# A change to a kernel

A Trainium2 kernel in raw Bass. Each change is traced through the code before it is run; then its result is given, and at the end why.

## The inputs

The reference program's inputs, by name, type and shape:

~~~text
L0_attn_x: float32 [4, 512, 128]
L0_attn_w_qkv: float32 [384, 128]
L0_attn_b_qkv: float32 [384]
L0_attn_w_out: float32 [128, 128]
L0_attn_b_out: float32 [128]
L0_ffn_Wg: float32 [128, 8]
L0_ffn_W1: float32 [8, 128, 256]
L0_ffn_b1: float32 [8, 256]
L0_ffn_W2: float32 [8, 256, 128]
L0_ffn_b2: float32 [8, 128]
L0_c: float32 [4, 128]
L0_wmod: float32 [128, 768]
L1_attn_Wq: float32 [128, 128]
L1_attn_Wk: float32 [128, 128]
L1_attn_Wv: float32 [128, 128]
L1_attn_Wo: float32 [128, 128]
L1_attn_bo: float32 [128]
L1_attn_betas: float32 [1, 4, 1, 1]
L1_attn_mem: float32 [4, 32, 32]
L1_attn_z: float32 [4, 32, 1]
L1_ffn_Wqkv: float32 [6, 128, 3072]
L1_ffn_q_scale: float32 [6, 64]
L1_ffn_k_scale: float32 [6, 64]
L1_ffn_Wo: float32 [6, 1024, 128]
L1_ffn_ln_g: float32 [6, 128]
L1_ffn_ln_b: float32 [6, 128]
L1_ffn_W1: float32 [6, 128, 682]
L1_ffn_b1: float32 [6, 682]
L1_ffn_W2: float32 [6, 341, 128]
L1_ffn_b2: float32 [6, 128]
L1_c: float32 [4, 128]
L1_wmod: float32 [128, 768]
~~~

## The kernel

This version passes the check below. Parts that the changes do not touch are left out, as marked.

~~~python
import math
from contextlib import ExitStack
import numpy as np
import concourse.bass as bass
from concourse import mybir
F32 = mybir.dt.float32
F32R = mybir.dt.float32r
BF16 = mybir.dt.bfloat16
ALU = mybir.AluOpType
ACT = mybir.ActivationFunctionType
AX = mybir.AxisListType
P = 128
# ... lines 13 to 20 left out
DEPTH, HL, DL, WIN = 6, 16, 64, 32
INNER = HL * DL
PAIRS = HL // 2
# ... lines 24 to 27 left out
G = P // GW
# ... lines 29 to 31 left out
def shape_constants():
# ... lines 33 to 39 left out
    i = (p % WIN)[:, None]
    j = np.arange(2 * WIN)[None, :]
    ok = (i <= j) & (j <= i + WIN)
    first = ok & ~((p[:, None] < WIN) & (j < WIN))
    wmask = np.stack([np.where(ok, 0.0, BIG), np.where(first, 0.0, BIG)], 1).astype(f)
    half = np.arange(0, DL, 2, dtype=f)
    inv_freq = f(1.0) / f(10000.0) ** (half / f(DL))
# ... lines 47 to 49 left out
    base = (half + f(0.4 * DL)) / f(1.4 * DL)
    power = (t - S // 2) / f(WIN // 2)
    sc = base[None, :] ** power[:, None]
    sc = np.concatenate([sc, sc], -1)
    sign = np.where(np.arange(DL) < DL // 2, -1.0, 1.0).astype(f)
# ... lines 55 to 57 left out
    rot = rot.reshape(4, T, P, DL).transpose(2, 0, 1, 3).astype(f)
# ... lines 59 to 63 left out
class Chain:
    def __init__(self, eng, sem, base=0):
        self.eng, self.sem, self.base, self.n = eng, sem, base, 0
    def do(self, ins):
        self.mark(ins)
        self.settle()
    def mark(self, ins):
        ins.then_inc(self.sem, 1)
# ... lines 72 to 80 left out
def build(nc, ins, out):
    ctx = ExitStack()
    with ctx:
        def sb(name, shape, dt=F32):
            return ctx.enter_context(nc.sbuf_tensor(name, shape, dt))
        def here():
            return (nc.sbuf_base + 31) // 32 * 32
        def sem(name):
            return ctx.enter_context(nc.semaphore(name))
# ... lines 90 to 94 left out
        wmask = sb("wmask", [P, 2, 2 * WIN])
        rot = sb("rot", [P, 4, T, DL])
# ... lines 97 to 122 left out
        wo = sb("wo", [P, PAIRS, P])
# ... lines 124 to 126 left out
        qks = sb("qks", [P, 2, DEPTH + 1, DL])
        lcol = sb("lcol", [P, DEPTH, 9])
        rtab = sb("rtab", [P, 4, T, DL])
# ... lines 130 to 183 left out
        setup.at = pt_at
# ... lines 185 to 221 left out
        kT = a.take(PAIRS, WIN + S)
        Tm = a.take(HL, 2 * WIN)
        E0 = a.take(HL, 2 * WIN)
# ... lines 225 to 227 left out
        PT = a.take(PAIRS, P)
# ... lines 229 to 231 left out
        V2 = slab[:, 0:G * INNER].rearrange("p (b w f) -> p b w f", b=2, w=G)
        Ex = (E0, slab[:, G * INNER:(G + 1) * INNER].rearrange("p (h k) -> p h k", k=2 * WIN))
# ... lines 234 to 238 left out
        oo = ctx.enter_context(nc.psum_tensor("oo", [P, 2, S], F32))
# ... lines 240 to 242 left out
        AUX = oo[:, 1]
# ... lines 244 to 247 left out
        ld_q, ld_k, ld_v, ld_wo, ld_ff = sem("ld_q"), sem("ld_k"), sem("ld_v"), sem("ld_wo"), sem("ld_ff")
# ... lines 249 to 299 left out
        NORM_AT = {n_: i for i, n_ in enumerate(NORMS)}
        ENTERED = {n_: i for i, n_ in enumerate(n_ for n_ in NORMS if n_[0] != "A")}
        NORM_BANKS = {n_: (sc[:, 1], oo[:, 1]) for n_ in NORMS}
        for b_ in range(B):
            NORM_BANKS["A", b_] = (None, AUX)
            NORM_BANKS["D", b_] = (oo[:, 0], oo[:, 1])
# ... lines 306 to 308 left out
        NORM_BANKS["C", 3] = (oo[:, 0], oo[:, 1])
        LN_COLS = {"A": (CA, SA), "B": (CB, SB), "C": (6 + CA, 6 + SA), "D": (6 + CB, 6 + SB)}
        FFB = (oo, tr, oo)
        WOB = (sc[:, 0], oo[:, 1])
        LD_W = (ld_q, ld_k, ld_v)
        LNB_BANKS = (oo[:, 0], tr[:, 0])
        def wait(eng, s_, v_):
            if v_ > 0:
                eng.wait_ge(s_, v_)
        block = ctx.enter_context(nc.Block())
        N_CONST = []
        NB = DEPTH * B
        NTILE = NB * T
        class Slot:
            def __init__(self, l, b, t):
                self.l, self.b, self.t = l, b, t
                self.n = l * B + b
                self.g = self.n * T + t
                self.later = l > 0
                self.m1 = self.n - 1 if self.n >= 1 else None
                self.m2 = self.n - 2 if self.n >= 2 else None
                self.y0, self.y1 = b * S, (b - 1) % B * S
                self.ahead = None if b == B - 1 and l == DEPTH - 1 else (b + 1) % B * S
        def run_slots(slot):
            for l in range(DEPTH):
                for b in range(B):
                    for t in range(T):
                        slot(Slot(l, b, t))
        TX, TA, TZ, MY, MZ = NTILE - 3, NTILE - 2, NTILE - 1, NB - 2, NB - 1
        LAST_FF = {MY: (pj, tr, pj), MZ: (pj, sc, oo)}
        LAST_DOWN = {MY: tr[:, 0], MZ: tr[:, 1]}
        LAST_TURN = (sc[:, 1], sc[:, 0], tr[:, 0], pj[:, 0])
        @block.sync
        def _(sp):
            def load(dst, src, late=0):
                sp.dma_start(dst, src, allow_slow_non_contiguous=True).then_inc((ld_const, ld_mid, ld_late)[late], 16)
                N_CONST.append(late)
            x_v = ins["L0_attn_x"].rearrange("b (t p) k -> b p t k", p=P)
            def load_x(b):
                sp.dma_start(rows(b), x_v[b]).then_inc(ld_x[b], 16)
            load(ident[:, :], ins["ident"])
            load_x(0)
            for k in range(2):
                load(cT[:, k, :], ins[f"L{k}_c"].rearrange("b k -> k b"))
            for k in range(2):
                load(wmod[:, k, :], ins[f"L{k}_wmod"])
            load(wnat[:, 0:3, :], ins["L0_attn_w_qkv"].rearrange("(a n) k -> n a k", a=3))
            for k, n in enumerate(("L0_attn_w_out", "L1_attn_Wq", "L1_attn_Wk", "L1_attn_Wv", "L1_attn_Wo")):
                load(wnat[:, 3 + k, :], ins[n])
            load(beta[:, 0, :], ins["L1_attn_betas"].rearrange("a h b c -> (a h b c)").partition_broadcast(P))
            sp.wait_ge(zeroed, 1)
            for j in range(2):
                for c in range(3):
                    load(bst[c * GW:(c + 1) * GW, 0, j, :],
                         ins["L0_attn_b_qkv"][j * P:(j + 1) * P].rearrange("(g r) -> r g", g=G), 1)
            load(bv[:, :], ins["L0_attn_b_qkv"][2 * P:3 * P].partition_broadcast(P), 1)
            load(bout[:, 0:1], ins["L0_attn_b_out"].unsqueeze(1), 1)
            load(bout[:, 1:2], ins["L1_attn_bo"].unsqueeze(1), 1)
            load(hm[:, :], ins["hm"], 1)
            load(alibi, ins["alibi"], 1)
            for b in range(1, B):
                load_x(b)
            load(wg[:, :], ins["L0_ffn_Wg"], 2)
            load(mw1, ins["L0_ffn_W1"].rearrange("e k h -> k e h"), 2)
            load(mw2, ins["L0_ffn_W2"].rearrange("e (c k) n -> k e c n", c=2), 2)
            for c in range(2):
                load(mb1[:, :, c], ins["L0_ffn_b1"][:, c * P:(c + 1) * P].rearrange("e k -> k e"), 2)
            load(mb2[:, :], ins["L0_ffn_b2"], 2)
            load(rev[:, :, :], ins["rev"], 2)
            load(causal, ins["causal"], 2)
            sp.wait_ge(zeroed, 3)
            for h in range(H1):
                load(memz[h * D1:(h + 1) * D1, h * D1:(h + 1) * D1], ins["L1_attn_mem"][h], 2)
                load(memz[h * D1:(h + 1) * D1, P + h:P + h + 1], ins["L1_attn_z"][h], 2)
            load(wmask[:, :, :], ins["wmask"], 2)
            load(rot[:, :, :, :], ins["rot"], 2)
            load(qks[:, 0, 0:DEPTH, :], ins["L1_ffn_q_scale"].partition_broadcast(P), 2)
            load(qks[:, 1, 0:DEPTH, :], ins["L1_ffn_k_scale"].partition_broadcast(P), 2)
            for k, n in enumerate(("L1_ffn_ln_g", "L1_ffn_ln_b", "L1_ffn_b2")):
                load(lcol[:, :, k], ins[n].rearrange("l k -> k l"), 2)
            for k, (o, n) in enumerate(CH):
# ... lines 390 to 396 stand in the diff
                             ins["L1_ffn_Wqkv"][l:l + 1, :, k * INNER:(k + 1) * INNER]
# ... lines 398 to 405 stand in the diff
                             ).then_inc(ld_ff, 16)
                for k, (o, n) in enumerate(CH):
                    sp.dma_start(w2[0:n, k, :],
                                 ins["L1_ffn_W2"][l:l + 1, o:o + n, :].rearrange("a k n -> (a k) n")
                                 ).then_inc(ld_ff, 16)
            def windows(g, t):
                sp.wait_ge(v_cp, g * 2 + 2)
                wait(sp, o_mm, g - 1)
                for u in range(2):
                    f = slice(u * S, (u + 1) * S)
                    for w in range(1, G):
                        sp.dma_start(V2[u * DL:(u + 1) * DL, t % 2, w, :],
                                     Vt[(w - 1) * WIN:(w + 1) * WIN, t, f]).then_inc(v2_in[t % 2], 16)
                    sp.dma_start(V2[u * DL + WIN:(u + 1) * DL, t % 2, 0, :], Vt[0:WIN, t, f]
                                 ).then_inc(v2_in[t % 2], 16)
                    if t > 0:
                        sp.dma_start(V2[u * DL:u * DL + WIN, t % 2, 0, :], Vt[P - WIN:P, t - 1, f]
                                     ).then_inc(v2_in[t % 2], 16)
            def slot(s_):
                l, b, t, g = s_.l, s_.b, s_.t, s_.g
                if s_.later and b == 0 and t == 0:
                    qkv_weights(l, 2)
                layer_end = s_.ahead is not None and b == B - 1 and t == T - 1
                if layer_end:
                    qkv_weights(l + 1, 0)
                if g >= 1:
                    windows(g - 1, (t - 1) % T)
                if s_.later and b == 0 and t == 3:
                    wo_weights(l)
                if s_.later and b == 1 and t == 2:
                    ff_weights(l)
                if layer_end:
                    qkv_weights(l + 1, 1)
            def gate_spread(b):
                sp.wait_ge(s_ev, b + 1)
                sp.dma_start(gate_mem[b], sT[0:NE, :]).then_inc(gate_out, 16)
                if b == 0:
                    sp.wait_ge(pv_done, B * H0 // 4)
                if b >= 2:
                    sp.wait_ge(m_sc, (b - 1) * NE)
                sp.wait_ge(gate_out, b * 16 + 16)
                for n in range(TURNED, NE):
                    sp.dma_start(gate_rows[:, b % 2, n - TURNED, :], gate_mem[b, n].partition_broadcast(P)
                                 ).then_inc(gate_in[n], 16)
            for b in range(B):
                gate_spread(b)
            sp.wait_ge(scores, B * H0 * T + 3 * H1 * T)
            for k in range(3):
                sp.dma_start(wqkv[:, k, :], ins["L1_ffn_Wqkv"][0, :, k * INNER:(k + 1) * INNER]
                             ).then_inc(LD_W[k], 16)
            sp.wait_ge(pv_done, B // 2 * 10)
            wo_weights(0)
            ff_weights(0)
            sp.wait_ge(zeroed, 8)
            run_slots(slot)
            windows(TZ, T - 1)
            out_v = out.rearrange("b (t p) k -> b p t k", p=P)
            for b in range(B):
                sp.wait_ge(f_cp, b + 1)
                sp.dma_start(out_v[b], fout[:, b, :].rearrange("p (t k) -> p t k", k=P)).then_inc(st_out, 16)
            sp.wait_ge(st_out, 16 * B)
        n_const, n_mid, n_late = (16 * N_CONST.count(k) for k in range(3))
        def places(k):
            return (H0, H1)[k], k * B * H0, k * B * H0 * T, k * B * H0 // 4
        def made(k, b):
            return (k * B + b) * 2 * G
        @block.tensor
        def _(pe):
            def mm(o, l, r, start=True, stop=True, **k):
                return nc.tensor.matmul(o, l, r, start=start, stop=stop, **k)
            def tp(o, i):
                return nc.tensor.transpose(o, i, ident[0:i.shape[0], 0:i.shape[0]])
            def norm_in(sems, bank, src):
                for t in range(T):
                    last = tp(bank[:, t * P:(t + 1) * P], src[:, t * P:(t + 1) * P])
                last.then_inc(sems[0], 1)
            def norm_back(sems, bank, k):
                pe.wait_ge(sems[3], k + 1)
                for t in range(T):
                    last = tp(bank[:, t * P:(t + 1) * P], xn[:, t, :])
# ... lines 486 to 504 left out
            for k in range(2):
                for j in range(6):
                    last = mm(pj[:, 0, (6 * k + j) * B:(6 * k + j + 1) * B],
# ... lines 508 to 511 left out
            def stack(k, b, i, bank):
                mm(bank, wst[:, k, i % 2, i // 2, :], H(b)).then_inc(st_mm, 1)
            def value_rows(k, b, bank):
                for t in range(T):
                    last = mm(bank[:, t * P:(t + 1) * P], H(b)[:, t * P:(t + 1) * P], wT[:, 4 * k + 2, :])
# ... lines 517 to 525 left out
            def mem_query(b, bank):
                mm(bank, wT[:, 4, :], H(b)).then_inc(qk_mm, 1)
            def memory(b, banks):
                pe.wait_ge(elu_s, b + 1)
                for t in range(T):
                    last = mm(banks[t // 2][:, (t % 2) * (P + H1):(t % 2 + 1) * (P + H1)],
# ... lines 532 to 541 left out
            def out_project(k, b, bank):
                pe.wait_ge(of_ev, k * B + b + 1)
                mm(bank, wT[:, 4 * k + 3, :], OS[b % 2]).then_inc(prj, 1)
            def group_out(k, g):
                gb = places(k)[3]
                pe.wait_ge(o_copied, gb + g + 1)
                for t in range(T):
                    last = tp(oo[:, 0, t * P:(t + 1) * P], OTs[:, t * P:(t + 1) * P])
# ... lines 550 to 560 left out
            def weigh(k, g, i, lo, hi):
                nh = places(k)[0]
                for j in range(lo, hi):
                    for r in range(4):
                        h, q = 4 * g + r, slice(32 * r, 32 * r + 32)
                        last = mm(oo[q, 0, i * P:(i + 1) * P], VH[(h // nh + k) % 2][:, j, h % nh, :],
                                  PTh[:, h % PTR, BLK[i] + j, :], start=(j == 0), stop=(j == i),
                                  skip_group_check=True)
                if j == T - 1:
                    last.then_inc(pv_done, 1)
            def heads(k, h0, h1, each):
                nh, hb, sbs, gb = places(k)
                for h in range(h0, h1 + 2):
# ... lines 574 to 579 left out
                    for i in range(T):
                        if h < h1:
# ... lines 582 to 586 left out
                            mm(SBANK[n % 3][:, 0:(i + 1) * P], q_[:, i * P:(i + 1) * P],
# ... lines 588 to 612 left out
            def first_layer(h):
# ... lines 614 to 616 left out
                if b < B - 1:
# ... lines 618 to 629 left out
                    for f, i in enumerate(FILL.get(r, ())):
# ... lines 631 to 634 left out
                        stack(0, b + 1, i, oo[:, 0] if f else AUX)
                    if r == 12:
                        pe.wait_ge(o_tok, h // 4 - 1)
                        value_rows(0, b + 1, oo[:, 0])
# ... lines 639 to 656 left out
            def logits(b, bank):
                for t in range(T):
                    last = mm(bank[:, t * NE:(t + 1) * NE], H(b)[:, t * P:(t + 1) * P], wg[:, :])
                last.then_inc(lg_mm, 1)
            def up(j):
                b, n = divmod(j, NE)
                for c in range(2):
                    if j >= 1:
                        pe.wait_ge(m_relu, j * 2 - 1 + c)
                    mm(pj[:, c], mw1[:, n, c * P:(c + 1) * P], H(b)).then_inc(m_h, 1)
# ... lines 667 to 676 left out
            def down(j):
                b, n = divmod(j, NE)
                if n == 0:
# ... lines 680 to 684 left out
                    mm(oo[:, 0], mb2[:, :], sT[0:NE, :], stop=False)
                pe.wait_ge(m_sc, j + 1)
                for c in range(2):
                    last = mm(oo[:, 0], mw2[:, n, c, :], hsc[:, j % 2, c, :], start=False,
                              stop=(n == NE - 1 and c == 1))
                last.then_inc(m_y, 1)
            def beside(b, n):
# ... lines 692 to 707 left out
                if b >= 2:
# ... lines 709 to 711 left out
                    if n == 3:
                        memory(b - 2, (sc[:, 1], oo[:, 1]))
# ... lines 714 to 745 left out
            def second_layer():
# ... lines 747 to 769 left out
                out_turn(1, 1, oo[:, 0])
# ... lines 771 to 774 left out
                out_project(1, 1, oo[:, 0])
# ... lines 776 to 784 left out
                    if h == 8:
                        ln_back_("D", 0)
                    if h == 9:
                        pe.wait_ge(x_add, 2 * B + 2)
                        ln_in_("D", 1)
                    if h == 11:
                        pe.wait_ge(y_in, 2)
                        ln_back_("D", 1)
                    if h == 16:
                        pe.wait_ge(y_in, 3)
                        out_turn(1, 2, AUX)
                    if h == 17:
                        out_project(1, 2, AUX)
                heads(1, 8, 16, ending)
                group_out(1, 3)
                for u in range(2):
                    mm(sc[:, u], ident[:, :], YT[:, 0:S])
            def crossing(g, at):
                if (g, at) == (0, 1):
                    out_turn(1, 3, tr[:, 0])
                    pe.wait_ge(x_add, 2 * B + 3)
                    pe.wait_ge(o_tok, B * H0 // 4 + 4)
                    ln_in_("D", 2)
                if (g, at) == (0, 2):
                    out_project(1, 3, tr[:, 1])
                if (g, at) == (1, 1):
                    ln_back_("D", 2)
                    pe.wait_ge(x_add, 2 * B + 4)
                    ln_in_("D", 3)
                if (g, at) == (2, 1):
                    pe.wait_ge(y_in, 4)
                    ln_back_("D", 3)
            normed("A", 0)
            stack_banks(0, 0, 0, 4)
            pe.wait_ge(x_in, 1)
            value_rows(0, 0, sc[:, 0])
            stack_banks(0, 0, 4, 8)
            heads(0, 0, B * H0, into_experts)
            experts()
            second_layer()
            def project(g, t, c):
                if c < 2:
                    wait(pe, v_cp, g * 2 - 1 + c)
                else:
                    pe.wait_ge(rot_ev, g * 4 + c - 1)
                x_, w_ = slice(t * P, (t + 1) * P), slice(c % 2 * S, (c % 2 + 1) * S)
                k = c // 2
                mm(pj[:, c % 2], xs_hi[:, x_], w_hi[k][:, w_], stop=False)
                mm(pj[:, c % 2], xs_hi[:, x_], w_lo[:, k, w_], start=False, stop=False)
                mm(pj[:, c % 2], xs_lo[:, x_], w_hi[k][:, w_], start=False).then_inc(pj_mm, 1)
            def turn(g, t, j):
                pe.wait_ge(qk_rdy, g * 2 + j // 2 + 1)
                for u in range(4):
                    pr = 4 * (j % 2) + u
                    last = tp(tr[:, j % 2, u * P:(u + 1) * P], ra[:, t % 2, j // 2, pr * P:(pr + 1) * P])
                last.then_inc(qk_tr, 1)
            def turn_probs(g, j):
                pe.wait_ge(en_ok, g + 1)
                for u in range(4):
                    pr = 4 * j + u
                    last = tp(tr[:, j, u * P:(u + 1) * P], Ex[g % 2][:, 2 * pr:2 * pr + 2, :])
                last.then_inc(e_tr, 1)
            def window_scores(g, t, i):
                pe.wait_ge(qk_cp, g * 4 + 3 + i)
                if i == 0:
                    pe.wait_ge(masked, g + 1)
                for pr in range(4 * i, 4 * i + 4):
                    for u in range(2):
                        d = slice(u * DL, (u + 1) * DL)
                        for w in range(G):
                            last = mm(sc[w * WIN:(w + 1) * WIN, u, pr * 2 * WIN:(pr + 1) * 2 * WIN],
                                      qT[d, pr, w * WIN:(w + 1) * WIN],
                                      kT[d, pr, t * P + w * WIN:t * P + (w + 2) * WIN],
                                      start=False, stop=True, skip_group_check=True)
                if i == 1:
                    last.then_inc(sc_mm, 1)
            def values(g, i):
                n, t = divmod(g, T)
                if i == 0:
                    pe.wait_ge(pt_cp, g * 2 + 2)
# ... lines 865 to 878 stand in the diff
                o, w = CH[k]
                mm(bank[0:w, 0], w1[:, DI + o:DI + o + w], hB)
                mm(bank[0:w, 1], w1[:, o:o + w], hB).then_inc(w1_mm, 1)
            def slot(s_):
                l, b, t, n, g = s_.l, s_.b, s_.t, s_.n, s_.g
                m1, m2 = s_.m1, s_.m2
                def turn_q():
                    for j in range(2):
                        if g >= 2:
                            pe.wait_ge(qk_cp, (g - 2) * 4 + 3 + j)
                        if t == 1 and m2 is not None and j == 0:
                            pe.wait_ge(lnb_out, m2 + 1)
                        if t == 2 and m2 is not None:
                            pe.wait_ge(ff_ev, m2 * FFC + 2)
                        turn(g - 1, t - 1, j)
                def turn_k():
                    for j in range(2):
                        if g >= 3:
                            pe.wait_ge(pt_cp, (g - 3) * 2 + j + 1)
                        else:
                            pe.wait_ge(qk_cp, (g - 1) * 4 + j + 1)
                        turn(g - 1, t - 1, 2 + j)
                def probs():
                    for j in range(2):
                        pe.wait_ge(qk_cp, (g - 1) * 4 + j + 1)
                        turn_probs(g - 3, j)
                def banks_free():
                    if g == 3:
                        pe.wait_ge(y_in, B + 1)
                    if t == 0 and m2 is not None:
                        pe.wait_ge(lnb_norm, m2 + 1)
                    if t == 1 and m2 is not None:
                        pe.wait_ge(ff_ev, m2 * FFC + 1)
                    if t == 2 and m2 is not None:
                        pe.wait_ge(y_ff, m2 + 2)
                    if t == 3 and m1 is not None:
                        pe.wait_ge(y_att, m1 * 2 + 2)
                def wo_half(m, i):
                    pe.wait_ge(o_cp, (m * T + 2 + 2 * i) * 2)
                    half = slice(i * (S // 2), (i + 1) * (S // 2))
                    for p_ in range(PAIRS):
                        last = mm(WOB[i][:, half], wo[:, p_, :], oT[:, p_, half], start=(p_ == 0),
                                  stop=(p_ == PAIRS - 1))
                    if i == 0:
                        last = mm(sc[:, 0, S // 2:S], w_hi[0][:, 0:P], xs_hi[:, 0:S // 2], start=False,
                                  skip_group_check=True)
                    last.then_inc(wo_mm, 1)
                def ff_down(m):
                    pe.wait_ge(ff_ev, m * FFC + 3)
                    for k, (o, w) in enumerate(CH):
                        last = mm(oo[:, 0], w2[0:w, k, :], fa[0:w, k, :], start=(k == 0), stop=(k == FFC - 1))
                    last.then_inc(w2_mm, 1)
                if b == 0 and t == 0:
                    pe.wait_ge(wl_ok[0], l + 1)
                if t < 2:
                    pe.wait_ge(xs_l, n * 2 + t + 1)
                project(g, t, 0)
                project(g, t, 1)
                if g > 0:
                    crossing(g, 1)
                if t == 1 and m2 is not None:
                    pe.wait_ge(o_cp, (g - 3) * 2)
                    pe.wait_ge(lnb_out, m2 + 1)
                    if b == 2:
                        pe.wait_ge(ld_ff, l * 64 + 64)
                    ff_up(m2, 0, FFB[0])
                if t == 3 and m1 is not None:
                    wo_half(m1, 1)
                if g >= 1:
# ... lines 948 to 954 stand in the diff
                    pe.wait_ge(o_cp, (g - 3) * 2)
                    ff_down(m2)
                if b == 0 and t == 0:
                    pe.wait_ge(wl_ok[1], l + 1)
                project(g, t, 2)
                if g == 0:
                    crossing(g, 1)
                if g >= 3:
                    probs()
                project(g, t, 3)
                crossing(g, 2)
                if g >= 3:
                    banks_free()
                    values(g - 3, 0)
                if g >= 1:
                    turn_k()
                if g >= 3:
                    values(g - 3, 1)
                if t == 0 and m2 is not None:
                    pe.wait_ge(qk_cp, (g - 1) * 4 + 3)
                    norm_back(LNB, LNB_BANKS[1], m2)
                if b == 0 and t == 0:
                    pe.wait_ge(wl_ok[2], l + 1)
                project(g, t, 4)
                if g == 1:
                    pe.wait_ge(zeroed, 10)
                if g >= 1:
                    window_scores(g - 1, (t - 1) % T, 0)
                if t == 1 and m2 is not None:
                    pe.wait_ge(qk_cp, g * 4)
                    ff_up(m2, 1, FFB[1])
                if t == 3 and m1 is not None:
                    pe.wait_ge(xs_f, m1 + 1)
                    pe.wait_ge(o_cp, (g - 2) * 2)
                    norm_in(LNB, LNB_BANKS[0], xsF)
                project(g, t, 5)
                if t == 1 and m2 is not None:
                    pe.wait_ge(o_cp, (g - 2) * 2)
                    pe.wait_ge(ff_ev, m2 * FFC + 1)
                    ff_up(m2, 2, FFB[2])
                if g >= 1:
                    window_scores(g - 1, (t - 1) % T, 1)
            def final(b):
                pe.wait_ge(x_fin, b + 1)
                for t in range(T):
                    last = tp(LAST_TURN[b][:, t * P:(t + 1) * P], fin[:, b, t * P:(t + 1) * P])
                last.then_inc(f_tr, 1)
            def last_out_project(i):
                half = slice(i * (S // 2), (i + 1) * (S // 2))
                for p_ in range(PAIRS):
                    last = mm(WOB[i][:, half], wo[:, p_, :], oT[:, p_, half], start=(p_ == 0),
                              stop=(p_ == PAIRS - 1))
                last.then_inc(wo_mm, 1)
            def last_down(m):
                for k, (o, w) in enumerate(CH):
                    pe.wait_ge(ff_ev, m * FFC + max(k, 1) + 1)
                    last = mm(LAST_DOWN[m], w2[0:w, k, :], fa[0:w, k, :], start=(k == 0), stop=(k == FFC - 1))
                last.then_inc(w2_mm, 1)
            def drain():
                for j in range(2):
                    pe.wait_ge(qk_cp, (TZ - 1) * 4 + 3 + j)
                    turn(TZ, T - 1, j)
                for j in range(2):
                    pe.wait_ge(qk_cp, TZ * 4 + j + 1)
                    turn_probs(TX, j)
                pe.wait_ge(lnb_norm, MY + 1)
                values(TX, 0)
                for j in range(2):
                    pe.wait_ge(pt_cp, TX * 2 + j + 1)
                    turn(TZ, T - 1, 2 + j)
                values(TX, 1)
                pe.wait_ge(qk_cp, TZ * 4 + 3)
                norm_back(LNB, LNB_BANKS[1], MY)
                window_scores(TZ, T - 1, 0)
                window_scores(TZ, T - 1, 1)
                pe.wait_ge(lnb_out, MY + 1)
                for j in range(2):
                    turn_probs(TA, j)
                pe.wait_ge(v_cp, TZ * 2 + 2)
                ff_up(MY, 0, LAST_FF[MY][0])
# ... lines 1035 to 1054 left out
                norm_in(LNB, oo[:, 0], xsF)
# ... lines 1056 to 1066 left out
        def _(ve):
# ... lines 1068 to 1144 left out
            def low(k, b, i, bank):
                g_, j = i // 2, i % 2
                q = slice((j + 1) * GW, (j + 2) * GW)
# ... lines 1148 to 1204 left out
            def group_out(k, g):
# ... lines 1206 to 1208 left out
                s_ = slice(4 * g % (2 * H0), 4 * g % (2 * H0) + 4)
                ve.wait_ge(o_tr, gb + g + 1)
                o = OT(k, b).rearrange("p t (h d) -> p t h d", d=d)[:, :, gl:gl + 4, :]
                i_ = oo[:, 0].rearrange("p (t h d) -> p t h d", t=T, d=PADH)
# ... lines 1213 to 1256 left out
            def first_layer(h):
# ... lines 1258 to 1260 left out
                if b < B - 1:
# ... lines 1262 to 1264 left out
                    for f, i in enumerate(FILL.get(r, ())):
                        low(0, b + 1, i, oo[:, 0] if f else AUX)
                    if r == 12:
                        value_rows(0, b + 1, oo[:, 0])
# ... lines 1269 to 1315 left out
            def add_experts(b):
                ve.wait_ge(m_y, (b + 1) * NE)
                ch.do(v.tensor_scalar(tmp[:, :], oo[:, 0], modT[:, b, GB:GB + 1], None, ALU.mult))
                v.tensor_tensor(X(b), X(b), tmp[:, :], ALU.add).then_inc(x_add, 1)
            def experts():
                for j in range(NE * B):
# ... lines 1322 to 1345 left out
                    if b >= 2:
# ... lines 1347 to 1350 left out
                        if n == 3:
                            memory(b - 2, (sc[:, 1], oo[:, 1]))
# ... lines 1353 to 1369 left out
            def second_layer():
# ... lines 1371 to 1389 left out
                add_out(1, 1, oo[:, 0])
# ... lines 1391 to 1423 left out
            def table_rows(l, dst):
                for k in range(2):
                    qv = qks[:, k, l:l + 1, :]
                    v.tensor_tensor(dst[:, 2 * k], rot[:, 2 * k], qv.broadcast_to([P, T, DL]), ALU.mult)
                    for u in range(2):
                        h_ = slice(u * DL // 2, (u + 1) * DL // 2)
                        o_ = slice((1 - u) * DL // 2, (2 - u) * DL // 2)
                        last = v.tensor_tensor(dst[:, 2 * k + 1, :, h_], rot[:, 2 * k + 1, :, h_],
                                               qks[:, k, l:l + 1, o_].broadcast_to([P, T, DL // 2]),
# ... lines 1433 to 1441 left out
            def rotate(g, t, c):
# ... lines 1443 to 1445 left out
                src = pj[:, c % 2].rearrange("p (h u d) -> p h u d", u=2, d=DL // 2)
                tc_ = rtab[:, 2 * k, t, :].rearrange("p (u d) -> p u d", u=2)
                ts_ = rtab[:, 2 * k + 1, t, :].rearrange("p (u d) -> p u d", u=2)
                wide = [P, PAIRS, 2, DL // 2]
                co = slice(hf * S, (hf + 1) * S)
                v.tensor_tensor(ra[:, t % 2, k, co].rearrange("p (h u d) -> p h u d", u=2, d=DL // 2), src,
                                tc_.unsqueeze(1).broadcast_to(wide), ALU.mult)
                v.tensor_tensor(rb[:, k, co].rearrange("p (h u d) -> p h u d", u=2, d=DL // 2),
                                src[:, :, ::-1, :], ts_.unsqueeze(1).broadcast_to(wide), ALU.mult
                                ).then_inc(rot_ev, 1)
            def lengths(g, c):
                k, hf = c // 2, c % 2
                v.tensor_reduce(ss[:, k, hf * PAIRS:(hf + 1) * PAIRS, 0],
                                sq[:, c % 2].rearrange("p (h d) -> p h d", d=DL), AX.X, ALU.add
# ... lines 1460 to 1464 left out
            def soft1(g):
                ve.wait_ge(sc_mm, g + 1)
                s_v = sc[:, :, :].rearrange("p u (a b) -> p (u a) b", b=2 * WIN)
                v.tensor_reduce(mx, s_v, AX.X, ALU.max).then_inc(mx_ok, 1)
                ve.wait_ge(mx_ok, g + 1)
                v.tensor_tensor(Tm.rearrange("p (a u) b -> p u a b", u=2),
                                sc[:, :, :].rearrange("p u (a b) -> p u a b", b=2 * WIN),
                                mx.rearrange("p (u a) -> p u a", u=2).unsqueeze(3)
                                .broadcast_to([P, 2, PAIRS, 2 * WIN]), ALU.subtract).then_inc(t_sub, 1)
# ... lines 1474 to 1501 left out
            def slot(s_):
# ... lines 1503 to 1523 left out
                if t == 2 and m2 is not None:
                    add_ff(m2, oo[:, 0])
# ... lines 1526 to 1564 left out
            def drain():
# ... lines 1566 to 1579 left out
                ln_stats(LNB, oo[:, 0], MZ, MZ)
                ln_apply(LNB, oo[:, 0], MZ)
# ... lines 1582 to 1591 left out
        def _(ac):
            def act(o, i, f, **k):
                return nc.scalar.activation(o, i, f, **k)
            def log_exp_tables():
                nc.scalar.add_instruction(mybir.InstLoadActFuncSet(
                    name=nc.get_next_instruction_name(), act_func_set_id=LOG_EXP, ins=[], outs=[]))
# ... lines 1598 to 1626 left out
            def group_out(k, g):
# ... lines 1628 to 1631 left out
                act(OTs, oo[:, 0], ACT.Copy).then_inc(o_copied, 1)
# ... lines 1633 to 1658 left out
            def first_layer(h):
# ... lines 1660 to 1662 left out
                if b < B - 1:
                    if r == 2:
                        norm_end("A", b + 1)
                    for f, i in enumerate(FILL.get(r, ())):
                        high(0, b + 1, i, oo[:, 0] if f else AUX)
# ... lines 1668 to 1702 left out
            def second_layer():
# ... lines 1704 to 1713 left out
                out_copy(1, 1, oo[:, 0])
# ... lines 1715 to 1743 left out
            def shifted(dst, y, lo, hi):
                act(dst[0:hp, lo:hi], y[0:hp, lo:hi], ACT.Copy)
                a_ = max(lo, 1)
                return act(dst[hp:P, a_:hi], y[hp:P, a_ - 1:hi - 1], ACT.Copy)
# ... lines 1748 to 1765 left out
            def copy_v(g, t, c):
                ac.wait_ge(pj_mm, g * 6 + c + 5)
                act(Vt[:, t, :].rearrange("p (u a d) -> p a u d", u=2, d=DL)[:, 4 * c:4 * c + 4],
                    pj[:, c].rearrange("p (a u d) -> p a u d", u=2, d=DL), ACT.Copy).then_inc(v_cp, 1)
# ... lines 1770 to 1774 left out
            def take_qk_part(g, t, j):
                ac.wait_ge(qk_tr, g * 4 + j + 1)
                src = tr[:, j % 2].rearrange("p (a b) -> p a b", b=P)
                pr = slice(4 * (j % 2), 4 * (j % 2) + 4)
                dst = qT[:, pr, :] if j < 2 else kT[:, pr, WIN + t * P:WIN + (t + 1) * P]
                act(dst, src, ACT.Copy).then_inc(qk_cp, 1)
            def mask(g, t):
                wait(ac, t_sub, g)
                act(sc[:, :, :].rearrange("p u (a b) -> p (u a) b", b=2 * WIN),
                    wmask[:, 1 if t == 0 else 0, :].unsqueeze(1).broadcast_to([P, HL, 2 * WIN]), ACT.Copy
                    ).then_inc(masked, 1)
            def take_probs(g, j):
# ... lines 1787 to 1789 left out
                act(PT[:, 4 * j:4 * j + 4, :], tr[:, j].rearrange("p (a b) -> p a b", b=P), ACT.Copy
                    ).then_inc(pt_cp, 1)
            def take_out(g, j):
# ... lines 1793 to 1799 left out
                act(oT[:, 4 * j:4 * j + 4, t * P:(t + 1) * P], oo[:, j].rearrange("p (a b) -> p a b", b=P),
# ... lines 1801 to 1915 left out
        def _(gp):
# ... lines 1917 to 1949 left out
            p_.memset(V2, 0.0).then_inc(zeroed, 1)
# ... lines 1951 to 1963 left out
            def scaled(g, t, k):
                gp.wait_ge(sum_ok, g * 2 + k + 1)
                gp.wait_ge(newt, g * 8 + 4 * k + 4)
                r3 = ra[:, t % 2, k, :].rearrange("p (h d) -> p h d", d=DL)
                p_.tensor_tensor(r3, r3, rs[:, k, :].unsqueeze(2).broadcast_to([P, HL, DL]), ALU.mult
                                 ).then_inc(qk_rdy, 1)
            def low_half(k, y, lo, hi):
# ... lines 1971 to 1975 left out
                a_ = max(lo, 1)
                p_.tensor_tensor(xs_lo[hp:P, a_:hi], y[hp:P, a_ - 1:hi - 1], xs_hi[hp:P, a_:hi], ALU.subtract
# ... lines 1978 to 1982 left out
            def normalise(g):
                gp.wait_ge(ri_ok, g + 1)
                e_ = Ex[g % 2]
                p_.tensor_tensor(e_, e_, ri.unsqueeze(2).broadcast_to([P, HL, 2 * WIN]), ALU.mult
# ... lines 1987 to 2013 left out
            p_.memset(kT[:, :, 0:WIN], 0.0).then_inc(zeroed, 1)
# ... lines 2015 to 2019 left out
_INS = ['L0_attn_x', 'L0_attn_w_qkv', 'L0_attn_b_qkv', 'L0_attn_w_out', 'L0_attn_b_out', 'L0_ffn_Wg',
        'L0_ffn_W1', 'L0_ffn_b1', 'L0_ffn_W2', 'L0_ffn_b2', 'L0_c', 'L0_wmod', 'L1_attn_Wq', 'L1_attn_Wk',
        'L1_attn_Wv', 'L1_attn_Wo', 'L1_attn_bo', 'L1_attn_betas', 'L1_attn_mem', 'L1_attn_z',
        'L1_ffn_Wqkv', 'L1_ffn_q_scale', 'L1_ffn_k_scale', 'L1_ffn_Wo', 'L1_ffn_ln_g', 'L1_ffn_ln_b',
# ... lines 2024 to 2037 left out
~~~

## The check

Each version is built for the chip and then run in the instruction-level simulator with its race detector on. The run must end, and the outputs must be finite and agree with the reference within bounds. A version can fail by a data race, a semaphore race, a deadlock, NaN or inf, wrong values, a read of memory that it has not written, or a refusal by the build. The simulator fills memory that was never written with NaN and refuses most reads of bytes that still belong to an earlier tile. The race detector takes semaphore waits and drains, with what follows from them, as order. Queue order serves between TensorE's matmuls and transposes, except in the row-tile case below; on another engine it does not order a compute instruction's write after an earlier compute instruction's read, whatever the distance. It also counts as data races, when nothing orders them, two engines on one PSUM bank and 32-partition quadrant, reads included; two matmuls from different row tiles of one tiling mode into one bank and quadrant; and two Pool instructions in which different Q7 cores both read or both write the same 16 partitions, the cores being counted from each operand's start partition. A wait on an engine's compute instruction covers its earlier compute instructions. Most reads of SBUF or PSUM bytes last written under another tensor's name are refused, padding included.

## Change 1, to the kernel above

~~~diff
--- before.py
+++ after.py
@@ -390,7 +390,7 @@
                 for part_ in range(2):
                     load(lcol[0:n, :, 3 + 3 * part_ + k],
                          ins["L1_ffn_b1"][:, part_ * DI + o:part_ * DI + o + n].rearrange("l k -> k l"), 2)
-            w_v = ins["L1_ffn_Wo"].rearrange("l (p k) n -> l k p n", k=P)
+            w_v = ins["L1_ffn_Wo"].rearrange("l (p e u k) n -> l e u k p n", e=2, u=2, k=DL)
             def qkv_weights(l, k):
                 wait(sp, pj_mm, (l * (T * B) - 1) * 6 + 2 + 2 * k)
                 sp.dma_start(wqkv[:, k, :],
@@ -398,8 +398,10 @@
                              .rearrange("a k n -> (a k) n")).then_inc(LD_W[k], 16)
             def wo_weights(l):
                 wait(sp, wo_mm, l * (2 * B))
-                sp.dma_start(wo[:, :, :], w_v[l:l + 1].rearrange("a k p n -> (a k) p n")
-                             ).then_inc(ld_wo, 16)
+                for e in range(2):
+                    for u in range(2):
+                        c = (u + e) % 2
+                        sp.dma_start(wo[c * DL:(c + 1) * DL, e::2, :], w_v[l, e, u]).then_inc(ld_wo, 16)
             def ff_weights(l):
                 wait(sp, w2_mm, l * B)
                 sp.dma_start(w1[:, :], ins["L1_ffn_W1"][l:l + 1].rearrange("a k n -> (a k) n")
@@ -865,14 +867,16 @@
                     pe.wait_ge(v2_in[t % 2], (n * 20 + 10 * (t // 2) + 10) * 16 if t % 2 else
                                (n * 18 + 10 * (t // 2) + 8) * 16)
                     wait(pe, o_cp, g * 2)
-                for a_ in range(4):
+                for a0 in (0, 2):
                     for w in range(G):
                         q = slice(w * WIN, (w + 1) * WIN)
-                        for u in range(2):
-                            d, k = slice(u * DL, (u + 1) * DL), (u + i) % 2
-                            pr = 4 * k + a_
-                            last = mm(oo[d, k, a_ * P + w * WIN:a_ * P + (w + 1) * WIN],
-                                      V2[d, t % 2, w, pr * DL:(pr + 1) * DL], PT[d, pr, q], skip_group_check=True)
+                        for a_ in (a0, a0 + 1):
+                            for u in range(2):
+                                d, c, k = slice(u * DL, (u + 1) * DL), (u + a_) % 2, (u + i) % 2
+                                pr = 4 * k + a_
+                                last = mm(oo[c * DL:(c + 1) * DL, k, a_ * P + w * WIN:a_ * P + (w + 1) * WIN],
+                                          V2[d, t % 2, w, pr * DL:(pr + 1) * DL], PT[d, pr, q],
+                                          skip_group_check=True)
                 if i == 1:
                     last.then_inc(o_mm, 1)
             def ff_up(m, k, bank):
@@ -948,7 +952,7 @@
                     turn_q()
                 if t == 1 and m1 is not None:
                     if b == 1:
-                        pe.wait_ge(ld_wo, l * 16 + 16)
+                        pe.wait_ge(ld_wo, l * 64 + 64)
                     pe.wait_ge(t_sub, g - 1)
                     wo_half(m1, 0)
                 if t == 2 and m2 is not None:
~~~

### Trace

1. Hunks in order.
 - `w_v`: the DRAM view of `L1_ffn_Wo` is split as `(p e u k)`, with k=64 and e=u=2.
 - `wo_weights`: one DMA into `wo` becomes four, each incrementing `ld_wo` by 16. Each goes to `wo[c*DL:(c+1)*DL, e::2, :]`.
 - `values`: the loop order over `a_`, `w`, `u` changes, and the output partitions become those of `c=(u+a_)%2` instead of `u`. Buffers touched are `oo` banks 0 and 1, `V2` and `PT`.
 - `slot`: the PE wait on `ld_wo` goes from `l*16+16` to `l*64+64`.

2. DRAM view. INNER = 16*64 = 1024, so p = 1024/(2*2*64) = 4. Row index is ((2p+e)*2+u)*64+k, so the pair is 2p+e and the head inside it is u. `w_v[l, e, u]` has shape [k=64, p=4, n=128], with n contiguous. The destination is 64 partitions, four pairs e, e+2, e+4, e+6, and 128 columns, so the shapes agree. The runs are 512 bytes. The source needs three dims and the partition is dim 0 of the SBUF side, which meets the Trainium skill's rule (DMA page) that later dims stay inside a partition.

3. Coverage of `wo`. (e,u)=(0,0) gives c=0 and even pairs; (0,1) gives c=1 and even pairs; (1,0) gives c=1 and odd pairs; (1,1) gives c=0 and odd pairs. All 128 partitions of all eight pairs are written once and no two DMAs overlap. No part is left as NaN.

4. Semaphore `ld_wo`. Layer 0 ends at 64, layer 1 at 128, layer 5 at 384. The PE waits for 64, 128, ..., 384 at b=1, t=1. Could an increment of layer l+1 satisfy a wait of layer l? `wait(sp, wo_mm, l * (2 * B))` asks 8 for layer 1. Those eight increments come from `wo_half` calls of all four batches of layer 0, and the first of them follows the PE wait for 64. The new DMAs are therefore ordered after the old reads and the old wait. Four DMAs in flight share one semaphore, but the only printed wait is for the full sum. No other `ld_wo` wait is printed.

5. Values, i=0. Rows d = 64u:
 - `a_=0`: u=0 gives c=0, k=0, pr=0, so `oo[0:64,0]`; u=1 gives c=1, k=1, pr=4, so `oo[64:128,1]`.
 - `a_=1`: u=0 gives `oo[64:128,0]` with pr=1; u=1 gives `oo[0:64,1]` with pr=5.
 - `a_=3`, w=3: u=0 writes columns 480:512 of bank 0, partitions 64:128; u=1 the same columns of bank 1, partitions 0:64.
 For i=0 bank 0 belongs to row tile 0 alone and bank 1 to row tile 64 alone. For i=1 the banks swap owners. The union of i=0 and i=1 covers both halves of every `a_` block of both banks, so `take_out` reads nothing unwritten.

6. Values reaching the projection. For pair pr = 4k+a_, parity of pr equals parity of `a_`. The output of head u lies at c=(u+pr)%2. `take_out` copies `oo[:, j]` to `oT[:, 4 * j:4 * j + 4, ...]` without moving partitions. `wo` holds head u of pair pr at c=(u+e)%2 with e the parity of pr. The contraction `wo[:, p_, :]` with `oT[:, p_, half]`, both in `wo_half` and in `last_out_project`, sums the same products in permuted partitions. The operands `V2[d,...]` and `PT[d, pr, q]` both start at d, as before.

7. Operand legality. Stationary is [64, 64], moving [64, 32], output [64, 32] starting at partition 0 or 64. The Trainium skill (TensorE page) takes the row tile from the SBUF start and the column tile from the PSUM start. Positions (0,64) and (64,0) are both 64-aligned tiles. Each output stays inside one 2 KiB bank.

8. `has_written`. `mm` defaults to start=True and stop=True, so each matmul clears bits of its bank and two quadrants and overwrites. No value here is a sum over several matmuls, so cleared neighbour bits do no harm. `ff_down` finishes its group in `oo[:, 0]` before `probs()`, and no group of `oo` is open across `values`.

9. Does i=0 now meet a reader it did not meet before? Formerly i=0 wrote bank 0 partitions 0:64 and bank 1 partitions 64:128; now it writes all quadrants of both banks. The previous window's evacuation is covered by `wait(pe, o_cp, g * 2)`, at g=0 nothing, at g=3 six, at g=95 190. Other users are covered before `values(g - 3, 0)` by `banks_free()`: `y_in` at g=3, then `lnb_norm`, `ff_ev`, `y_ff` or `y_att` by t. The printed readers such as `add_ff(m2, oo[:, 0])` read all partitions, so the old i=0 already needed both banks free of them. A reader of only some quadrants could exist in omitted lines for the short last FF chunk. At t=2 `y_ff >= m2+2` belongs to this neighbourhood, but its increment is not printed.

10. Row tiles in one bank and quadrant. Can i=0 and i=1 collide? The last matmul of i=0 is row tile 64 into bank 1, partitions 0:64. The first of i=1 is u=0, k=1, c=0: row tile 0 into bank 1, partitions 0:64. This pairing is new, since formerly each half of partitions always had its own row tile. The Trainium skill (PSUM page) says such writes collide if concurrent, and queue order does not serve across row tiles.

11. What lies between them. In `slot`, `if g >= 1: turn_k()` stands between `values(g - 3, 0)` and `values(g - 3, 1)`, and g>=3 there. It issues eight transposes of `ra[:, ...]` over all 128 rows. Each uses both row halves, so it is not on a disjoint row tile from either neighbour. Queue order takes the i=0 matmuls before it and it before i=1. Its `pt_cp` waits do not themselves cover `values(...,0)`; the transposes carry the order. The drain does the same for TX, with `turn(TZ, T - 1, 2 + j)` between. For TA and TZ the calls fall in omitted lines 1035 to 1054. If they stand adjacent there, the pair of step 10 would be a bank conflict; the printed lines do not decide it.

12. Across windows: the last of window g, i=1, and the first of g+1, i=0, also swap row tiles. `wait(pe, o_cp, g * 2)` depends on `take_out`, whose data come after `o_mm`, so this is ordered. `o_mm` sits on the last matmul; the TensorE page has matmuls complete in program order and the check lets a wait cover earlier ones.

13. Weighing. Layout, DMA coverage and counts close. The riskiest new access is bank 1 partitions 0:64 passing from row tile 64 to row tile 0 between i=0 and i=1. `turn_k()` closes it in the steady state and `turn(TZ, T - 1, 2 + j)` for TX. The unprinted TA and TZ calls remain the main risk, as a PSUM bank conflict. On the printed lines the forecast is a pass, with modest confidence.

Verdict before the run: it passes the check (chance of passing: 57 in 100).

### Result

The version failed with a data race.

~~~text
PsumBankConflict: PSUM bank conflict (core 0): PE WRITE(oo) and the earlier PE WRITE(oo) both use PSUM bank 7, partitions 0-31, and nothing orders them: the earlier instruction is PE instruction #2776 and engine PE is only synchronized with PE instructions through #2741. PSUM collision: two Tensor Engine matmuls from different row tiles (stationary operands at SBUF partitions 64 and 0, tiling mode 64x64) write the same PSUM bank quadrant (partitions 0-63 and 0-63) without ordering. The PE array runs different row tiles of one tiling mode concurrently; on trn2 this is NRT error 1004 (PSUM_COLLISION) at 4 or more fp32 columns per matmul and silently wrong sums at 1-2 columns.
Prior Instruction I-5575 :  PE Matmult out=[dt.float32@oo_set+992:[[1024, 64], [1, 32]]] in=[dt.float32@arena_set+1780144:[[27504, 64], [1, 32]], dt.float32@slab_set+329664:[[5120, 64], [1, 64]]] start_tensor_calc=True stop_tensor_calc=True tile_size=(64, 64) tile_position=(64, 0) 
Current Instruction I-5588 :  PE Matmult out=[dt.float32@oo_set+512:[[1024, 64], [1, 32]]] in=[dt.float32@arena_set+19408:[[27504, 64], [1, 32]], dt.float32@slab_set+256:[[5120, 64], [1, 64]]] start_tensor_calc=True stop_tensor_calc=True tile_size=(64, 64) tile_position=(0, 0) 
  Fil
~~~

## Trying a fix

Step 10 named this pair; step 11 wrongly let `turn_k()` order it. The prior write, at `oo` offset 992 = 512 + 480, is bank 1, `a_=3`, `w=3`. Its stationary offset 329664 = 64*5120 + 1984 puts `V2` at partition 64, `pr=7`, so it ends i=0. The current write, at offset 512 with stationary offset 256 (partition 0, `pr=4`), opens i=1 on the same partitions 0:64. Both have `t % 2` zero, so the window is not TX; likely it is a steady-state one. Queue order through transposes does not serve across row tiles, and PE is synchronized only through #2741. The line with `c = (u + a_) % 2` set it off. A repair can make i=1 wait for the completion of i=0; placed in `values`, that also serves TA and TZ. The message is cut at "Fil".

~~~diff
--- before.py
+++ after.py
@@ -247,4 +247,5 @@
         ld_mid = sem("ld_mid")
         ld_q, ld_k, ld_v, ld_wo, ld_ff = sem("ld_q"), sem("ld_k"), sem("ld_v"), sem("ld_wo"), sem("ld_ff")
+        o_swap = sem("o_swap")
         st_out = sem("st_out")
         dve_c, pool_c = sem("dve_c"), sem("pool_c")
@@ -868,4 +869,6 @@
                                (n * 18 + 10 * (t // 2) + 8) * 16)
                     wait(pe, o_cp, g * 2)
+                if i == 1:
+                    pe.wait_ge(o_swap, g + 1)
                 for a0 in (0, 2):
                     for w in range(G):
@@ -878,6 +881,5 @@
                                           V2[d, t % 2, w, pr * DL:(pr + 1) * DL], PT[d, pr, q],
                                           skip_group_check=True)
-                if i == 1:
-                    last.then_inc(o_mm, 1)
+                last.then_inc((o_swap, o_mm)[i], 1)
             def ff_up(m, k, bank):
                 o, w = CH[k]
~~~

The last matmul of i=0 now raises `o_swap`, and i=1 waits for `g + 1`, which covers every earlier PE write of that window. The increment precedes the wait in one queue, so no deadlock arises while windows run in order. `o_mm` keeps one increment per window, and `o_cp` still orders i=1 before the next i=0. The risks are one more semaphore, an unprinted call order for TA and TZ, and a second fault hidden behind the first. A pass is likely. Chance of passing: 84 in 100.

The patched version passed the check.

The run confirms that a counted completion between i=0 and i=1 removes the fault; the patched version was not run on a chip. The patch cures it and keeps the new layout. "likely it is a steady-state one" can be settled: it is. That the patch "also serves TA and TZ" rested on left-out calls.

## Why change 1 failed

The rule that decides comes from the check: two matmuls from different row tiles of one tiling mode may not write one bank and quadrant unordered, and queue order does not serve there. Before the change, `oo[d, k, ...]` tied each quadrant to one row tile, so the swap of `k` between the calls never changed the owner of a quadrant.

Concurrent writes would harm a chip; whether the eight 128-row transposes in between would keep them apart there was not run.

The trace in hindsight. Step 11 went wrong: "Queue order takes the i=0 matmuls before it and it before i=1", with "the transposes carry the order". Step 10 had written that queue order does not serve across row tiles, and step 11 assumed, with no rule behind it, that full-array transposes restore it. The same step saw that the `pt_cp` waits do not cover `values(...,0)`, which already settled the race at g=3: after the transposes that those waits follow come three matmuls of `project(g, t, 3)` and 32 of `values`, so the waits end 35 instructions short.

Step 13 repeated the error by calling `turn_k()`, and `turn(TZ, T - 1, 2 + j)` for TX, the closing lines, and moved the risk to TA and TZ. The reported pair is not there: the 93 `values` windows before TX (0 to 92) alone issue 93*64=5952 PE matmuls, far beyond the index reported. The patched version puts the missing wait inside `values` itself.

Steps 3, 4 and 12 hold: the coverage of `wo`, the `ld_wo` counts, and the `o_cp` wait that orders one window after the last.

To carry over. When a change alters which row tile writes a PSUM bank and quadrant, look for a semaphore wait or a drain that covers the last matmul of the former row tile. Intervening full-height TensorE work does not count as that order in this check.
